# A change to a kernel

A Trainium2 kernel in raw Bass. Each change is traced through the code before it is run; then its result is given, and at the end why.

## The inputs

From the reference program:

~~~python
kernel_name = 'mk_macaron_d1_jaxref_r8_813a41'
~~~

The reference program's inputs, by name, type and shape:

~~~text
L0_attn_x: float32 [16, 512, 128]
L0_attn_Wq: float32 [128, 128]
L0_attn_bq: float32 [128]
L0_attn_Wk: float32 [128, 128]
L0_attn_bk: float32 [128]
L0_attn_Wv: float32 [128, 128]
L0_attn_bv: float32 [128]
L0_attn_Wo: float32 [128, 128]
L0_attn_bo: float32 [128]
L0_attn_head_mask: float32 [16]
L0_ffn_gate_w: float32 [8, 128]
L0_ffn_w_gate: float32 [8, 128, 176]
L0_ffn_w_up: float32 [8, 128, 176]
L0_ffn_w_down: float32 [8, 176, 128]
L0_ffn_sw_gate: float32 [128, 352]
L0_ffn_sw_up: float32 [128, 352]
L0_ffn_sw_down: float32 [352, 128]
~~~

## The kernel

This version passes the check below. Parts that the changes do not touch are left out, as marked.

~~~python
import concourse.bass as bass
from concourse import mybir
from contextlib import ExitStack
F32 = mybir.dt.float32
F32R = mybir.dt.float32r
BF16 = mybir.dt.bfloat16
ALU = mybir.AluOpType
ACT = mybir.ActivationFunctionType
AX = mybir.AxisListType
P = 128
D = 128
E, F, FS = 8, 176, 352
ROUTED, HID = E * F, E * F + FS
TILES = -(-HID // P)
RTILES = ROUTED // P
S = 512
NT = S // P
# ... lines 18 to 24 left out
PRODUCTS = ((0, 0), (0, 1), (1, 0))
# ... lines 26 to 30 left out
X_USES = ("m1", "o3", "norm", "out", "m2", "o0", "v", "x", "m3", "o1", "q", "k", "m0", "o2")
EPS = 1e-5
TOPK_EPS = 1e-20
SCALE = 2.5
# ... lines 35 to 45 left out
    def half(self, per, more=0):
        const = (self.k // 2) * per + more
        return const if isinstance(self.j, int) else self.j * per + const
    def step(self, n):
        return Turn(self.j, self.k + n)
    def of(self, dram):
        return dram[self.k] if isinstance(self.j, int) else dram[self.j * 2 + self.k]
def need(eng, sem, value):
    if isinstance(value, int) and value <= 0:
        return
    eng.wait_ge(sem, value)
# ... lines 57 to 67 left out
def setup(nc, dram, w, feed):
    with ExitStack() as ctx:
# ... lines 70 to 72 left out
        down = sb("down_full", [P, TILES, D])
        wq, wk = sb("wq_full", [P, D]), sb("wk_full", [P, D])
        wo, mask_rows = sb("wo_full", [P, D]), sb("mask_rows", [P, 1])
        selector = sb("selector_full", [PARTS * E, P])
# ... lines 77 to 82 left out
        bank = ctx.enter_context(nc.psum_tensor("p_setup", [P, S], F32))
        begin, second = Turn(0, 0), Turn(0, 1)
# ... lines 85 to 95 left out
        def _(sp):
            feed.load_in(sp, begin)
            feed.load_in(sp, second)
            sp.dma_start(w.gate_w[:], dram["gate_w_t"]).then_inc(gate_w_loaded, 16)
            sp.dma_start(w.rank[:], dram["rank"]).then_inc(rank_loaded, 16)
# ... lines 101 to 111 left out
            for dst, name in ((w.bv, "bv"), (w.bo, "bo")):
                sp.dma_start(dst[:], dram[name].rearrange("(a n) -> a n", a=1)
                             .to_broadcast([P, dram[name].shape[0]])).then_inc(attn_loaded, 16)
            sp.wait_ge(attn_loaded, 16 * 7)
        @block.tensor
        def _(pe):
            pe.wait_ge(ident_loaded, 16)
            feed.prep_transpose(pe, bank, begin)
            feed.prep_transpose(pe, bank, second)
            pe.wait_ge(gate_w_loaded, 16)
            feed.prep_logits(pe, bank, begin)
        @block.scalar
        def _(act):
# ... lines 125 to 135 left out
            feed.norm_apply(act, second)
            for n, (loaded, value, full, high, _) in enumerate(splits):
                act.wait_ge(loaded, value)
                nc.scalar.activation(high, full, ACT.Copy).then_inc(high_done, 1)
                if n == 0:
                    feed.xt_copy(act, bank, begin)
                    feed.xt_copy(act, bank, second)
# ... lines 143 to 157 left out
        def _(dve):
# ... lines 159 to 161 left out
            feed.norm_stats(dve, second)
            for part in range(3):
                feed.norm_var(dve, begin, part)
            for n, (_, _, full, high, low) in enumerate(splits):
                dve.wait_ge(high_done, n + 1)
                nc.vector.tensor_tensor(low, full, high.bitcast(F32), ALU.subtract).then_inc(low_done, 1)
                if n == 0:
# ... lines 169 to 172 left out
                    nc.vector.tensor_copy(w.selector[0:PARTS * E, :], selector[:])
                if n == 1:
                    dve.wait_ge(rank_loaded, 16)
                    for part in range(feed.EARLY_PARTS):
                        feed.route(dve, bank, begin, part)
            dve.wait_ge(attn_loaded, 16 * 7)
            nc.vector.tensor_scalar(w.wo[:], wo[:], mask_rows[:], None, ALU.mult)
            dve.wait_ge(low_done, len(splits))
class NormBuffers:
    def __init__(self, sb):
        self.stats = sb("stats", [P, NT, 6])
        self.mean_sum, self.mean_diff, self.m2 = sb("mean_sum", [P, NT]), sb("mean_diff", [P, NT]), sb("m2", [P, NT])
        self.mean, self.diff2, self.var_within = sb("mean", [P, NT]), sb("diff2", [P, NT]), sb("var_within", [P, NT])
        self.var_eps, self.rstd = sb("var_eps", [P, NT]), sb("rstd", [P, NT])
def normalisation(nc, dve, x_in, xn, n, x_in_loaded, stats_done, var_ready, rstd_ready, normed, xn_turned):
    V = nc.vector
    STEPS = 3
    def norm_stats(b):
# ... lines 191 to 193 left out
        last.then_inc(stats_done, 1)
    def norm_var(b):
        even_mean, even_m2, odd_mean, odd_m2 = (n.stats[:, :, i] for i in (1, 2, 4, 5))
        dve.wait_ge(stats_done, b.count(STEPS, 1))
        V.tensor_tensor(n.mean_sum[:], even_mean, odd_mean, ALU.add)
        V.tensor_tensor(n.mean_diff[:], even_mean, odd_mean, ALU.subtract)
        V.tensor_tensor(n.m2[:], even_m2, odd_m2, ALU.add).then_inc(stats_done, 1)
        dve.wait_ge(stats_done, b.count(STEPS, 2))
        V.tensor_scalar(n.mean[:], n.mean_sum[:], 0.5, None, ALU.mult)
        V.scalar_tensor_tensor(n.diff2[:], n.mean_diff[:], 0.25, n.mean_diff[:], ALU.mult, ALU.mult)
        V.tensor_scalar(n.var_within[:], n.m2[:], 1.0 / D, EPS, ALU.mult, ALU.add).then_inc(stats_done, 1)
        dve.wait_ge(stats_done, b.count(STEPS, 3))
        need(dve, rstd_ready, b.count(1))
        V.tensor_tensor(n.var_eps[:], n.diff2[:], n.var_within[:], ALU.add).then_inc(var_ready, 1)
    def norm_apply(b):
        dve.wait_ge(rstd_ready, b.count(1, 1))
        need(dve, xn_turned, b.count(1))
        for t in range(NT):
            last = V.tensor_scalar(xn[:, t, :], x_in[b.par][:, t, :], n.mean[:, t:t + 1],
                                   n.rstd[:, t:t + 1], ALU.subtract, ALU.mult)
        last.then_inc(normed, 1)
    return norm_stats, norm_var, norm_apply
def statistics(nc, dve, x_in, n, x_in_loaded, stats_done, var_ready, applied, steps_applied):
    V = nc.vector
    STEPS = 3
    def norm_stats(b):
# ... lines 220 to 222 left out
        last.then_inc(stats_done, 1)
    def norm_var(b):
        even_mean, even_m2, odd_mean, odd_m2 = (n.stats[:, :, i] for i in (1, 2, 4, 5))
        dve.wait_ge(stats_done, b.count(STEPS, 1))
        V.tensor_tensor(n.mean_sum[:], even_mean, odd_mean, ALU.add)
        V.tensor_tensor(n.mean_diff[:], even_mean, odd_mean, ALU.subtract)
        V.tensor_tensor(n.m2[:], even_m2, odd_m2, ALU.add).then_inc(stats_done, 1)
        dve.wait_ge(stats_done, b.count(STEPS, 2))
        need(dve, applied, b.count(steps_applied))
        V.tensor_scalar(n.mean[:], n.mean_sum[:], 0.5, None, ALU.mult)
        V.scalar_tensor_tensor(n.diff2[:], n.mean_diff[:], 0.25, n.mean_diff[:], ALU.mult, ALU.mult)
        V.tensor_scalar(n.var_within[:], n.m2[:], 1.0 / D, EPS, ALU.mult, ALU.add).then_inc(stats_done, 1)
        dve.wait_ge(stats_done, b.count(STEPS, 3))
        V.tensor_tensor(n.var_eps[:], n.diff2[:], n.var_within[:], ALU.add).then_inc(var_ready, 1)
    return norm_stats, norm_var
class AttentionFront:
    NORM_STEPS = 3
    PACK_DMA = (2 * len(PRODUCTS) + MAX_PARTS) * 16
    def __init__(self, nc, ctx, w, src):
# ... lines 242 to 245 left out
        self.x_in = pair(sb, "x_in", [P, NT, D])
        self.centred, self.xn = sb("centred", [P, NT, D]), sb("xn", [P, NT, D])
# ... lines 248 to 253 left out
        self.stats_done, self.var_ready, self.norm_step = sem("stats_done"), sem("var_ready"), sem("norm_step")
# ... lines 255 to 262 left out
    def pack_block(self, sp, b, o, c):
        part = PRODUCTS[c][o == "k"]
        sp.wait_ge((self.high_ready, self.low_ready)[part][o], b.count(1, 1))
        sp.dma_start(self.w.pack[o][b.par][c:P:STEP, :, :].bitcast(F32), (self.high, self.low)[part][o][:].bitcast(F32))\
            .then_inc(self.packed[b.par], 16)
    def clear_max_rows(self, sp, b):
        for m in range(MAX_PARTS):
            sp.dma_start(self.w.pack["q"][b.par][max_row(m):P:ROWS, :, :].bitcast(F32),
                         self.w.zero_rows[:].unsqueeze(1).to_broadcast([QUAD, NQ, S])).then_inc(self.packed[b.par], 16)
    def turn_x(self, pe, bank, b, n):
        need(pe, self.x_bank_drained, n)
        pe.wait_ge(self.norm_step, b.count(self.NORM_STEPS, self.NORM_STEPS))
        for t in range(NT):
            last = self.nc.tensor.transpose(bank[:, t * P:(t + 1) * P], self.xn[:, t, :], self.w.ident[:])
        last.then_inc(self.x_bank_filled, 1)
    def project_qk(self, pe, bank, b, weights, n):
# ... lines 279 to 281 left out
        matmul(bank[:], weights[0][:], self.xt_high[:], start=True, stop=False)
        matmul(bank[:], weights[1][:], self.xt_high[:], start=False, stop=False)
        matmul(bank[:], weights[0][:], self.xt_low[:], start=False, stop=True).then_inc(self.x_bank_filled, 1)
    def project_v(self, pe, bank, n):
        pe.wait_ge(self.x_bank_drained, n)
        for t in range(NT):
            last = self.nc.tensor.matmul(bank[:, t * P:(t + 1) * P], self.xt[:, t * P:(t + 1) * P], self.w.wv[:],
                                         start=True, stop=True)
        last.then_inc(self.x_bank_filled, 1)
    def x_copy(self, act, bank, b, n):
        act.wait_ge(self.x_bank_filled, n + 1)
        need(act, self.xt_low_ready, b.count(1))
        self.nc.scalar.activation(self.xt[:], bank[:], ACT.Copy).then_inc(self.x_bank_drained, 1)
# ... lines 295 to 297 left out
    def operand(self, act, bank, b, o, bias, n):
        act.wait_ge(self.x_bank_filled, n + 1)
        need(act, self.low_ready[o], b.count(1))
        self.nc.scalar.activation(self.full[o][:], bank[:], ACT.Identity, bias=bias[:])\
# ... lines 302 to 307 left out
    def centre(self, pool, b):
        per_row = self.norm.mean[:].unsqueeze(2).to_broadcast([P, NT, D])
        pool.wait_ge(self.var_ready, b.count(1, 1))
        self.nc.gpsimd.tensor_tensor(self.centred[:], self.x_in[b.par][:], per_row, ALU.subtract)\
            .then_inc(self.norm_step, 1)
    def root(self, pool, b):
        pool.wait_ge(self.var_ready, b.count(1, 1))
        self.nc.gpsimd.tensor_tensor(self.norm.rstd[:], self.norm.var_eps[:], self.w.minus_half[:, 0:NT], ALU.pow)\
            .then_inc(self.norm_step, 1)
    def scale(self, pool, b, turned):
        per_row = self.norm.rstd[:].unsqueeze(2).to_broadcast([P, NT, D])
        pool.wait_ge(self.norm_step, b.count(self.NORM_STEPS, 2))
        need(pool, self.x_bank_filled, turned)
        self.nc.gpsimd.tensor_tensor(self.xn[:], self.centred[:], per_row, ALU.mult).then_inc(self.norm_step, 1)
    def x_rest(self, pool, b):
        pool.wait_ge(self.xt_high_ready, b.count(1, 1))
        self.nc.gpsimd.tensor_tensor(self.xt_low[:], self.xt[:], self.xt_high[:].bitcast(F32),
                                     ALU.subtract).then_inc(self.xt_low_ready, 1)
    def operand_low(self, pool, b, o):
        pool.wait_ge(self.high_ready[o], b.count(1, 1))
        self.nc.gpsimd.tensor_tensor(self.low[o][:], self.full[o][:], self.high[o][:].bitcast(F32), ALU.subtract)\
            .then_inc(self.low_ready[o], 1)
    def values(self, dve, bank, b, n):
        w = self.w
        dve.wait_ge(self.x_bank_filled, n + 1)
        self.nc.vector.tensor_tensor(w.values[b.par][:, :, :, 0:HD],
                                     bank[:].rearrange("p (t h d) -> p t h d", t=NT, d=HD),
                                     w.bv[:].rearrange("p (h d) -> p h d", d=HD).unsqueeze(1)
                                     .to_broadcast([P, NT, HEADS, HD]), ALU.add).then_inc(self.x_bank_drained, 1)
class FeedBuffers:
    def __init__(self, nc, ctx):
# ... lines 339 to 341 left out
        self.x_in = pair(sb, "x_in", [P, NT, D])
        self.xn = pair(sb, "xn", [P, NT, D])
        self.xt = pair(sb, "xt", [P, S])
        self.xt_high, self.xt_low = pair(sb, "xt_high", [P, S], F32R), pair(sb, "xt_low", [P, S], F32R)
        self.stats = sb("stats", [P, NT2, 6])
        self.moment = {n: sb(n, [P, NT2]) for n in
                       ("mean_sum", "mean_diff", "m2", "mean", "diff2", "var_within", "var_eps", "rstd", "shift")}
        self.small = {n: sb(n, [P, NT2, E]) for n in
                      ("z", "tanh", "first_ranks", "first", "z2", "is_second", "second_ranks", "second",
                       "chosen", "denominator", "exps", "inverse", "scores", "picked", "combine", "rest")}
        self.one = {n: sb(n, [P, NT2]) for n in
                    ("top", "first_rank", "top2", "second_rank", "total", "total_inv", "sum2", "sum2_eps", "sum2_inv")}
        self.combine_parts = sb("combine_parts", [P, NT2, PARTS * E], BF16)
class Feed:
    ROUTE_PARTS = (2, 3, 3, 3, 4, 3, 4, 4)
    ROUTE_STEPS = sum(ROUTE_PARTS)
    EARLY_PARTS = 4
    STATS_STEPS = 4
    def __init__(self, nc, ctx, name, w, buffers, src):
        self.nc, self.w = nc, w
        sem = lambda n: ctx.enter_context(nc.semaphore(f"{name}_{n}"))
        pair = lambda make, n, *a: [make(f"{n}{i}", *a) for i in range(2)]
        self.x_in, self.xn, self.xt = buffers.x_in, buffers.xn, buffers.xt
        self.xt_high, self.xt_low, self.stats = buffers.xt_high, buffers.xt_low, buffers.stats
        self.moment, self.small, self.one = buffers.moment, buffers.small, buffers.one
        self.combine_parts = buffers.combine_parts
        self.x_in_loaded = pair(sem, "x_in_loaded")
        self.stats_done, self.var_ready, self.rstd_ready = sem("stats_done"), sem("var_ready"), sem("rstd_ready")
        self.shift_ready = sem("shift_ready")
        self.normed, self.xn_turned, self.xt_copied = sem("normed"), sem("xn_turned"), sem("xt_copied")
        self.xt_high_ready, self.xt_low_ready = sem("xt_high_ready"), sem("xt_low_ready")
        self.logits_ready, self.z_ready, self.tanh_ready = sem("logits_ready"), sem("z_ready"), sem("tanh_ready")
# ... lines 374 to 379 stand in the diff
    def prep_transpose(self, pe, bank, b):
        pe.wait_ge(self.normed, b.count(1, 1))
        if b.par == 0:
            need(pe, self.combine_copied, b.half(1))
        else:
            pe.wait_ge(self.xt_copied, b.count(1))
        for t in range(NT):
            last = self.nc.tensor.transpose(bank[:, t * P:(t + 1) * P], self.xn[b.par][:, t, :], self.w.ident[:])
        last.then_inc(self.xn_turned, 1)
    def prep_logits(self, pe, bank, b):
        pe.wait_ge(self.xt_copied, b.count(1, 2))
        for t in range(2 * NT):
            half, cols = t // NT, slice(t % NT * P, (t % NT + 1) * P)
            last = self.nc.tensor.matmul(bank[:, t * E:(t + 1) * E], self.xt[half][:, cols],
                                    self.w.gate_w[:], start=True, stop=True)
        last.then_inc(self.logits_ready, 1)
    def norm_apply(self, act, b):
        act.wait_ge(self.shift_ready, b.half(1, 1))
        need(act, self.xn_turned, b.count(1, -1))
        for t in range(NT):
            at = b.par * NT + t
            last = self.nc.scalar.activation(self.xn[b.par][:, t, :], self.x_in[b.par][:, t, :], ACT.Identity,
                                        bias=self.moment["shift"][:, at:at + 1], scale=self.moment["rstd"][:, at:at + 1])
        last.then_inc(self.normed, 1)
    def xt_copy(self, act, bank, b):
        act.wait_ge(self.xn_turned, b.count(1, 1))
        need(act, self.logits_ready, b.half(1))
        need(act, self.xt_low_ready, b.count(1, -1))
        self.nc.scalar.activation(self.xt[b.par][:], bank[:], ACT.Copy).then_inc(self.xt_copied, 1)
    def xt_split(self, act, b):
        act.wait_ge(self.xt_copied, b.count(1, 1))
        self.nc.scalar.activation(self.xt_high[b.par][:], self.xt[b.par][:], ACT.Copy).then_inc(self.xt_high_ready, 1)
    def tanh(self, act, b):
        act.wait_ge(self.z_ready, b.half(1, 1))
        self.nc.scalar.activation(self.small["tanh"][:], self.small["z"][:], ACT.Tanh, scale=0.5).then_inc(self.tanh_ready, 1)
    def rstd_duo(self, pool, b):
        pool.wait_ge(self.var_ready, b.half(1, 1))
        need(pool, self.normed, b.count(1))
        self.nc.gpsimd.tensor_tensor(self.moment["rstd"][:], self.moment["var_eps"][:], self.w.minus_half[:],
                                ALU.pow).then_inc(self.rstd_ready, 1)
    def xt_rest(self, pool, b):
        pool.wait_ge(self.xt_high_ready, b.count(1, 1))
        self.nc.gpsimd.tensor_tensor(self.xt_low[b.par][:], self.xt[b.par][:], self.xt_high[b.par][:].bitcast(F32),
                                ALU.subtract).then_inc(self.xt_low_ready, 1)
    def norm_stats(self, dve, b):
        V = self.nc.vector
        dve.wait_ge(self.x_in_loaded[b.par], b.half(16, 16))
# ... lines 427 to 460 stand in the diff
            done[0] += 1
            dve.wait_ge(self.route_step, b.half(self.ROUTE_STEPS, done[0]))
# ... lines 463 to 509 stand in the diff
    NT2 = 2 * NT
    with ExitStack() as ctx:
        sb = lambda n, shape, dt=F32: ctx.enter_context(nc.sbuf_tensor(f"{name}_{n}", shape, dt))
        pb = lambda n, shape=(P, S): ctx.enter_context(nc.psum_tensor(f"{name}_{n}", list(shape), F32))
        sem = lambda n: ctx.enter_context(nc.semaphore(f"{name}_{n}"))
        pair = lambda make, n, *a: [make(f"{n}{i}", *a) for i in range(2)]
        x_res = pair(sb, "x_res", [P, NT, D])
        x_out = pair(sb, "x_out", [P, NT, D])
        combine_t = sb("combine_t", [P, 2, S], BF16)
        silu = pair(sb, "silu", [P, S])
        gated = pair(sb, "gated", [P, S])
        hidden = [sb(f"hidden{i}", [P, S]) for i in range(RING)]
        hid_high = [sb(f"hid_high{i}", [P, S], F32R) for i in range(RING)]
        hid_low = [sb(f"hid_low{i}", [P, S], F32R) for i in range(RING)]
        yt = sb("yt", [P, S])
        p_gate, p_up = pair(pb, "p_gate"), pair(pb, "p_up")
        p_spread = pb("p_spread")
        p_y = pair(pb, "p_y")
        p_prep = pb("p_prep")
        x_res_loaded, stored = pair(sem, "x_res_loaded"), pair(sem, "stored")
        zeroed = sem("zeroed")
        gate_ready, up_ready, spread_ready = sem("gate_ready"), sem("up_ready"), sem("spread_ready")
        silu_ready, gated_ready, weighted_ready = sem("silu_ready"), sem("gated_ready"), sem("weighted_ready")
        high_ready, low_ready, down_done = sem("high_ready"), sem("low_ready"), sem("down_done")
        y_copied, y_turned, out_ready = sem("y_copied"), sem("y_turned"), sem("out_ready")
        xt_high, xt_low = feed.xt_high, feed.xt_low
        xt_low_ready, combine_turned, combine_copied = feed.xt_low_ready, feed.combine_turned, feed.combine_copied
        src_b = src.rearrange("(b p t) d -> b p t d", p=P, t=NT)
# ... lines 538 to 546 left out
        def _(sp):
            def batch(b, first, last):
# ... lines 549 to 562 left out
                if not first:
# ... lines 564 to 572 left out
        def _(pe):
# ... lines 574 to 577 left out
            def prep_combine(b):
                pe.wait_ge(feed.route_step, b.half(feed.ROUTE_STEPS, feed.ROUTE_STEPS))
                out = p_prep[:].bitcast(BF16)
                for t in range(NT2):
                    last = nc.tensor.transpose(out[0:PARTS * E, t * P:(t + 1) * P],
# ... lines 583 to 592 left out
            def spread(b):
                need(pe, weighted_ready, b.count(RTILES))
                pe.wait_ge(combine_copied, b.half(1, 1))
# ... lines 596 to 609 left out
            def batch(b, first, last):
                pe.wait_ge(xt_low_ready, b.count(1, 1))
                for f in range(TILES):
# ... lines 613 to 615 left out
                    elif not first:
                        down(b.step(-1), TILES + f - LAG)
                    if f == (1 if first else 0):
                        if first:
                            prep_combine(b)
                        spread(b)
                    if f == 4 and not first:
                        final_transpose(b.step(-1))
                    if followed(b) and b.par == 0:
                        if f == 8:
                            feed.prep_transpose(pe, p_prep, b.step(2))
                        if f == 11:
                            feed.prep_transpose(pe, p_prep, b.step(3))
                    if followed(b) and b.par == 1:
                        if f == 0:
                            feed.prep_logits(pe, p_prep, b.step(1))
# ... lines 632 to 634 left out
            def front_piece(at):
                c, d = following
                if at == 10:
                    pe.wait_ge(combine_copied, NB // 2)
                    front.turn_x(pe, p_prep, c, 0)
                if at == 15:
                    front.project_qk(pe, p_prep, c, w.wq, 1)
                if at == 17:
                    front.project_qk(pe, p_prep, c, w.wk, 2)
                if at == 18:
                    front.project_v(pe, p_prep, 3)
                if at == 20:
                    front.turn_x(pe, p_prep, d, 4)
                if at == 25:
                    front.project_qk(pe, p_prep, d, w.wq, 5)
                if at == 26:
                    front.project_qk(pe, p_prep, d, w.wk, 6)
# ... lines 652 to 658 left out
        def _(act):
            def combine_copy(b):
                act.wait_ge(combine_turned, b.half(1, 1))
                need(act, spread_ready, b.count(1))
                nc.scalar.activation(combine_t[0:PARTS * E, :, :].rearrange("p b s -> p (b s)"),
                                     p_prep[:].bitcast(BF16)[0:PARTS * E, :], ACT.Copy).then_inc(combine_copied, 1)
# ... lines 665 to 674 left out
                    act.wait_ge(gated_ready, b.count(TILES, f + 1))
                need(act, down_done, b.count(TILES, f + 1 - RING))
                nc.scalar.activation(hid_high[s][0:n, :], hidden[s][0:n, :], ACT.Copy).then_inc(high_ready, 1)
            def y_copy(b):
                act.wait_ge(down_done, b.count(TILES, TILES))
                need(act, y_turned, b.count(1))
                nc.scalar.activation(yt[:], p_y[b.par][:], ACT.Copy).then_inc(y_copied, 1)
            def batch(b, first, last):
                for f in range(TILES):
                    silu_tile(b, f)
                    if first and f == 1:
                        combine_copy(b)
                    if f > 0:
                        high_tile(b, f - 1)
                    elif not first:
                        high_tile(b.step(-1), TILES - 1)
                    if f == 3 and not first:
                        y_copy(b.step(-1))
                    if f == 5 and not last:
                        need(act, up_ready, b.step(1).count(TILES, -TILES))
                        feed.xt_split(act, b.step(1))
                    if followed(b) and b.par == 0:
                        if f == 6:
                            feed.norm_apply(act, b.step(2))
                        if f == 8:
                            feed.norm_apply(act, b.step(3))
                        if f == 9:
                            feed.xt_copy(act, p_prep, b.step(2))
                        if f == 12:
                            feed.xt_copy(act, p_prep, b.step(3))
                    if followed(b) and b.par == 1:
                        if f == 3:
                            feed.tanh(act, b.step(1))
                        if f == 12:
                            combine_copy(b.step(1))
                    front_piece(front_slot(b, f))
            def front_piece(at):
                c, d = following
                if at == 11:
                    front.x_copy(act, p_prep, c, 0)
                if at == 12:
                    front.x_split(act, 0)
                if at == 16:
                    front.operand(act, p_prep, c, "q", w.bq, 1)
                if at == 17:
                    front.operand_high(act, c, "q", 1)
                if at == 18:
                    front.operand(act, p_prep, c, "k", w.bk, 2)
                if at == 19:
                    front.operand_high(act, c, "k", 2)
                if at == 21:
                    front.x_copy(act, p_prep, d, 4)
                if at == 22:
                    front.x_split(act, 4)
                if at == 25:
                    front.operand(act, p_prep, d, "q", w.bq, 5)
                if at == 26:
                    front.operand_high(act, d, "q", 5)
                if at == 27:
                    front.operand(act, p_prep, d, "k", w.bk, 6)
            feed.tanh(act, Turn(0, 0))
            all_batches(act, batch)
            high_tile(Turn(0, NB - 1), TILES - 1)
            if front:
# ... lines 739 to 741 left out
        def _(pool):
            def low_tile(b, f):
                n, s = width(f), slot(b, f)
                pool.wait_ge(high_ready, b.count(TILES, f + 1))
                nc.gpsimd.tensor_tensor(hid_low[s][0:n, :], hidden[s][0:n, :],
                                        hid_high[s][0:n, :].bitcast(F32), ALU.subtract).then_inc(low_ready, 1)
            def batch(b, first, last):
                for f in range(TILES):
                    if f > 0:
                        low_tile(b, f - 1)
                    elif not first:
# ... lines 753 to 758 left out
            def front_piece(at):
# ... lines 760 to 764 left out
                if at == 8:
                    front.scale(pool, c, 0)
# ... lines 767 to 772 left out
                if at == 16:
                    front.scale(pool, d, 1)
# ... lines 775 to 788 left out
        def _(dve):
            V = nc.vector
            def gated_tile(b, f):
                n, s = width(f), slot(b, f)
                dve.wait_ge(silu_ready, b.count(TILES, f + 1))
                dve.wait_ge(up_ready, b.count(TILES, f + 1))
                if f < RTILES:
                    out = gated[f % 2]
                else:
                    need(dve, low_ready, b.count(TILES, f + 1 - RING))
                    out = hidden[s]
                V.tensor_tensor(out[0:n, :], silu[f % 2][0:n, :], p_up[f % 2][0:n, :], ALU.mult).then_inc(gated_ready, 1)
            def weighted_tile(b, f):
                dve.wait_ge(gated_ready, b.count(TILES, f + 1))
                dve.wait_ge(spread_ready, b.count(1, 1))
                need(dve, low_ready, b.count(TILES, f + 1 - RING))
                V.tensor_tensor(hidden[slot(b, f)][:], gated[f % 2][:], p_spread[:], ALU.mult).then_inc(weighted_ready, 1)
            def residual(b):
                dve.wait_ge(y_turned, b.count(1, 1))
                dve.wait_ge(x_res_loaded[b.par], b.half(16, 16))
                need(dve, stored[b.par], b.half(16))
                V.scalar_tensor_tensor(x_out[b.par][:], p_y[b.par][:].rearrange("p (t d) -> p t d", d=D), 0.5,
                                       x_res[b.par][:], ALU.mult, ALU.add).then_inc(out_ready, 1)
            def batch(b, first, last):
                for f in range(TILES):
                    if 0 < f <= RTILES:
                        weighted_tile(b, f - 1)
                    gated_tile(b, f)
                    if f == 5 and not first:
                        residual(b.step(-1))
                    if followed(b) and b.par == 0:
# ... lines 820 to 831 stand in the diff
                if at == 2:
                    front_stats(c)
                if at == 3:
                    front_var(c)
                if at == 11:
                    front_stats(d)
                if at == 13:
                    front_var(d)
                if at == 19:
                    front.values(dve, p_prep, c, 3)
            if front:
                front_stats, front_var = statistics(nc, dve, front.x_in, front.norm, front.x_in_loaded,
                                                    front.stats_done, front.var_ready, front.norm_step,
                                                    front.NORM_STEPS)
            for part in range(feed.EARLY_PARTS, len(feed.ROUTE_PARTS)):
                feed.route(dve, p_prep, Turn(0, 0), part)
            all_batches(dve, batch)
            residual(Turn(0, NB - 1))
def attention(nc, w, front, feed, src, dst):
    UNITS = NQ * NT
    AHEAD = 8
    PAIRS = 2 * UNITS
    RING = 4 * QUAD
    MAX_DMA = MAX_PARTS * 16
    MAX_SPLIT = MAX_PARTS
    inv_sqrt = 1.0 / HD ** 0.5
    with ExitStack() as ctx:
        sb = lambda n, shape, dt=F32: ctx.enter_context(nc.sbuf_tensor(f"attn_{n}", shape, dt))
        pb = lambda n, shape=(P, S): ctx.enter_context(nc.psum_tensor(f"attn_{n}", list(shape), F32))
        sem = lambda n: ctx.enter_context(nc.semaphore(f"attn_{n}"))
        pair = lambda make, n, *a: [make(f"{n}{i}", *a) for i in range(2)]
        x_res = pair(sb, "x_res", [P, NT, D])
        x_bias = sb("x_bias", [P, NT, D])
        x_out = pair(sb, "x_out", [P, NT, D])
# ... lines 866 to 869 left out
        exps = [sb(f"exps{i}", [P, 2, S]) for i in range(RING // 2)]
        o_raw = pair(sb, "o_raw", [P, S])
        sums_inv = sb("sums_inv", [P, NT, QUAD])
        o_norm = sb("o_norm", [P, NT, D])
# ... lines 874 to 942 left out
        def _(pe):
# ... lines 944 to 966 left out
            def times_values(b, u):
# ... lines 968 to 975 left out
                for h in range(QUAD):
                    last = nc.tensor.matmul(p_o[h * COLS:(h + 1) * COLS, :],
                                            values[b.par][:, t, g * QUAD + h, :],
                                            exps[(2 * u + h // 2) % len(exps)][:, h % 2, :], start=t == 0, stop=t == NT - 1,
# ... lines 980 to 1024 left out
            def pieces(b, u, is_first, is_last):
# ... lines 1026 to 1035 left out
                if u == 5:
                    turn_max(b, 2, uses(b, "m2"))
# ... lines 1038 to 1055 left out
                if u == 14:
                    if is_last:
                        pe.wait_ge(feed.z_ready, 1)
# ... lines 1059 to 1081 left out
        def _(act):
# ... lines 1083 to 1087 left out
            def exponential(b, n):
                act.wait_ge(exp_tile, b.count(PAIRS, n + 1))
                need(act, pv_done, b.count(UNITS, (n - len(exps)) // 2 + 1))
                nc.scalar.activation(exps[n % len(exps)][:], score_bank("exp", b, n)[:], ACT.Exp, scale=inv_sqrt)\
# ... lines 1092 to 1117 left out
            def pieces(b, u, half, is_first):
# ... lines 1119 to 1128 left out
                if now == (5, 1):
                    copy_max(b, 2, uses(b, "m2"))
# ... lines 1131 to 1156 left out
        def _(pool):
            G = nc.gpsimd
            def split_max(b, g, turned):
# ... lines 1160 to 1162 left out
                G.tensor_tensor(out[:, 0, :, :], neg_max[g % 2][:], w.zeros[:], ALU.add).then_inc(max_split, 1)
                pool.wait_ge(max_split, b.count(MAX_SPLIT * NQ, MAX_SPLIT * g + 1))
                G.tensor_tensor(out[:, 1, :, :], neg_max[g % 2][:], out[:, 0, :, :].bitcast(F32), ALU.subtract)\
# ... lines 1166 to 1172 left out
            def add_bias(b, drained):
                pool.wait_ge(x_res_loaded[b.par], b.half(16, 16))
                need(pool, x_bank_drained, drained)
                G.tensor_tensor(x_bias[:], x_res[b.par][:], w.bo[:].unsqueeze(1).to_broadcast([P, NT, D]),
                                ALU.add).then_inc(bias_ready, 1)
            def batch(b, is_first, is_last):
# ... lines 1179 to 1183 left out
                if there(e):
                    front.centre(pool, e)
                    front.root(pool, e)
                    front.scale(pool, e, 5 if is_first else uses(a, "x") + 1)
                split_max(b, 2, uses(a, "m0") + 1 if not is_first else FIRST_USES.index("m0") + 1)
                add_bias(b, 0 if is_first else uses(b, "out") + 1)
                pack_max(b, 2, uses(b, "m2") + 1)
# ... lines 1191 to 1196 left out
                if there(c):
                    split_max(c, 0, uses(b, "m2") + 1)
# ... lines 1199 to 1209 left out
        def _(dve):
            V = nc.vector
            norm_stats, norm_var = statistics(nc, dve, front.x_in, front.norm, front.x_in_loaded,
                                              front.stats_done, front.var_ready, front.norm_step,
                                              front.NORM_STEPS)
            def take_max(b, u, half):
# ... lines 1216 to 1221 left out
                V.tensor_reduce(neg_max[g % 2][:, j:j + 2, t], score_bank("max", b, n)[:], AX.X, ALU.max,
# ... lines 1223 to 1226 left out
            def normalise(b, g, n):
                quads = p_x[:].rearrange("p (t h c) -> p t h c", t=NT, c=COLS)
                dve.wait_ge(x_bank_filled, n + 1)
                V.reciprocal(sums_inv[:], quads[:, :, :, HD]).then_inc(sums_inverted, 1)
                dve.wait_ge(sums_inverted, b.count(NQ, g + 1))
                out = o_norm[:, :, g * QUAD * HD:(g + 1) * QUAD * HD].rearrange("p t (h d) -> p t h d", d=HD)
                V.tensor_tensor(out, quads[:, :, :, 0:HD], sums_inv[:].unsqueeze(3)
                                .to_broadcast([P, NT, QUAD, HD]), ALU.mult).then_inc(x_bank_drained, 1)
            def residual(b, n):
# ... lines 1236 to 1238 left out
                V.tensor_tensor(x_out[b.par][:], p_x[:].rearrange("p (t d) -> p t d", d=D), x_bias[:],
                                ALU.add).then_inc(x_bank_drained, 1)
# ... lines 1241 to 1250 left out
            def feed_pieces(now):
# ... lines 1252 to 1256 left out
                if now in steps:
                    feed.norm_var(dve, following[0], steps[now])
                if now[0] in (12, 13):
                    feed.route(dve, p_x, following[0], 2 * (now[0] - 12) + now[1])
            def pieces(b, now, is_first):
                a, c, e = b.step(-1), b.step(1), b.step(2)
                if there(e):
                    if now == (2, 0):
                        norm_stats(e)
                    if now == (3, 0):
                        norm_var(e)
# ... lines 1268 to 1287 left out
class Weights:
    def __init__(self, nc, ctx):
        sb = lambda name, shape, dt=F32: ctx.enter_context(nc.sbuf_tensor(name, shape, dt))
        both = lambda name, shape: [sb(f"{name}_high", shape, F32R), sb(f"{name}_low", shape, F32R)]
        self.gate, self.up = both("gate", [P, HID]), both("up", [P, HID])
        self.down = both("down", [P, TILES, D])
        self.wq, self.wk = both("wq", [P, D]), both("wk", [P, D])
        self.wv, self.wo = sb("wv", [P, D]), sb("wo", [P, D])
        self.bq, self.bk, self.bv, self.bo = sb("bq", [P, 1]), sb("bk", [P, 1]), sb("bv", [P, D]), sb("bo", [P, D])
        self.gate_w = sb("gate_w", [P, E])
        self.rank = sb("rank", [P, NT, E])
# ... lines 1299 to 1305 left out
def program(nc, dram, out):
    after_ffn = nc.dram_tensor("after_ffn", [NB * S, D], F32, kind="Internal").ap()
    after_attn = nc.dram_tensor("after_attn", [NB * S, D], F32, kind="Internal").ap()
# ... lines 1309 to 1314 left out
        feed = Feed(nc, ctx, "ffn1", w, buffers, x)
# ... lines 1316 to 1320 left out
def kernel(**inputs):
# ... lines 1322 to 1333 left out
    arrays["rank"] = np.ascontiguousarray(np.broadcast_to(np.arange(E, 0, -1, dtype=np.float32), (P, NT, E)))
    tile_units = P // E
    units = lambda a: a.reshape(E, -1, RTILES, tile_units, a.shape[-1])
    by_tile = lambda a: units(a.transpose(0, 2, 1)[:, None]).transpose(4, 2, 0, 3, 1).reshape(D, ROUTED)
    arrays |= {"w_gate": by_tile(data["w_gate"]), "w_up": by_tile(data["w_up"]),
               "w_down": data["w_down"].reshape(E, RTILES, tile_units, D).transpose(0, 2, 1, 3).reshape(P, RTILES, D)}
    expert = np.arange(P) // tile_units
    arrays["selector"] = (np.arange(PARTS * E)[:, None] % E == expert[None, :]).astype(np.float32)
# ... lines 1342 to 1345 left out
    out = nc.dram_tensor("out", (NB, S, D), F32, kind="ExternalOutput").ap()
# ... lines 1347 to 1349 left out
~~~

## The check

Each version is built for the chip and then run in the instruction-level simulator with its race detector on. The run must end, and the outputs must be finite and agree with the reference within bounds. A version can fail by a data race, a semaphore race, a deadlock, NaN or inf, wrong values, a read of memory that it has not written, or a refusal by the build. The simulator fills memory that was never written with NaN and refuses most reads of bytes that still belong to an earlier tile. The race detector takes semaphore waits and drains, with what follows from them, as order. Queue order serves between TensorE's matmuls and transposes, except in the row-tile case below; on another engine it does not order a compute instruction's write after an earlier compute instruction's read, whatever the distance. It also counts as data races, when nothing orders them, two engines on one PSUM bank and 32-partition quadrant, reads included; two matmuls from different row tiles of one tiling mode into one bank and quadrant; and two Pool instructions in which different Q7 cores both read or both write the same 16 partitions, the cores being counted from each operand's start partition. A wait on an engine's compute instruction covers its earlier compute instructions. Most reads of SBUF or PSUM bytes last written under another tensor's name are refused, padding included.

## Change 1, to the kernel above

~~~diff
--- before.py
+++ after.py
@@ -374,6 +374,20 @@
         self.route_step = sem("route_step")
         self.combine_turned, self.combine_copied = sem("combine_turned"), sem("combine_copied")
         self.src_b = src.rearrange("(b p t) d -> b p t d", p=P, t=NT)
+    WIDE_IN_BANK = {"z": 1, "z2": 2, "is_second": 3, "second": 4, "chosen": 5, "denominator": 6, "inverse": 3,
+                    "combine": 2, "rest": 1}
+    NARROW_IN_BANK = {"first_rank": 0, "second_rank": 1, "total_inv": 2, "sum2": 3, "sum2_inv": 4,
+                      "mean_sum": 5, "m2": 6, "mean": 7, "var_within": 0}
+    def wide(self, name, bank):
+        if bank is None or name not in self.WIDE_IN_BANK:
+            return self.small[name][:]
+        at = self.WIDE_IN_BANK[name] * 2 * NT * E
+        return bank[:, at:at + 2 * NT * E].rearrange("p (t e) -> p t e", e=E)
+    def narrow(self, name, bank):
+        if bank is None or name not in self.NARROW_IN_BANK:
+            return (self.one[name] if name in self.one else self.moment[name])[:]
+        at = 7 * 2 * NT * E + self.NARROW_IN_BANK[name] * 2 * NT
+        return bank[:, at:at + 2 * NT]
     def load_in(self, sp, b):
         need(sp, self.normed, b.count(1, -1))
         sp.dma_start(self.x_in[b.par][:], b.of(self.src_b)).then_inc(self.x_in_loaded[b.par], 16)
@@ -427,34 +441,37 @@
         for t in range(NT):
             last = V.bn_stats(self.stats[:, b.par * NT + t, :], self.x_in[b.par][:, t, :])
         last.then_inc(self.stats_done, 1)
-    def norm_var(self, dve, b, part):
-        V, m = self.nc.vector, self.moment
+    def norm_var(self, dve, b, part, kept=None):
+        V, m = self.nc.vector, lambda name: self.narrow(name, kept)
         even_mean, even_m2, odd_mean, odd_m2 = (self.stats[:, :, i] for i in (1, 2, 4, 5))
         if part == 0:
             dve.wait_ge(self.stats_done, b.half(self.STATS_STEPS, 2))
-            V.tensor_tensor(m["mean_sum"][:], even_mean, odd_mean, ALU.add)
-            V.tensor_tensor(m["mean_diff"][:], even_mean, odd_mean, ALU.subtract)
-            V.tensor_tensor(m["m2"][:], even_m2, odd_m2, ALU.add).then_inc(self.stats_done, 1)
+            if kept is not None:
+                need(dve, self.combine_copied, b.half(1))
+            V.tensor_tensor(m("mean_sum"), even_mean, odd_mean, ALU.add)
+            V.tensor_tensor(m("mean_diff"), even_mean, odd_mean, ALU.subtract)
+            V.tensor_tensor(m("m2"), even_m2, odd_m2, ALU.add).then_inc(self.stats_done, 1)
         if part == 1:
             dve.wait_ge(self.stats_done, b.half(self.STATS_STEPS, 3))
             need(dve, self.shift_ready, b.half(1))
-            V.tensor_scalar(m["mean"][:], m["mean_sum"][:], 0.5, None, ALU.mult)
-            V.scalar_tensor_tensor(m["diff2"][:], m["mean_diff"][:], 0.25, m["mean_diff"][:], ALU.mult, ALU.mult)
-            V.tensor_scalar(m["var_within"][:], m["m2"][:], 1.0 / D, EPS, ALU.mult, ALU.add
+            V.tensor_scalar(m("mean"), m("mean_sum"), 0.5, None, ALU.mult)
+            V.scalar_tensor_tensor(m("diff2"), m("mean_diff"), 0.25, m("mean_diff"), ALU.mult, ALU.mult)
+            V.tensor_scalar(m("var_within"), m("m2"), 1.0 / D, EPS, ALU.mult, ALU.add
                             ).then_inc(self.stats_done, 1)
             dve.wait_ge(self.stats_done, b.half(self.STATS_STEPS, 4))
             need(dve, self.rstd_ready, b.half(1))
-            V.tensor_tensor(m["var_eps"][:], m["diff2"][:], m["var_within"][:], ALU.add).then_inc(self.var_ready, 1)
+            V.tensor_tensor(m("var_eps"), m("diff2"), m("var_within"), ALU.add).then_inc(self.var_ready, 1)
         if part == 2:
             dve.wait_ge(self.rstd_ready, b.half(1, 1))
             need(dve, self.normed, b.count(1))
-            V.scalar_tensor_tensor(m["shift"][:], m["mean"][:], -1.0, m["rstd"][:], ALU.mult, ALU.mult
+            V.scalar_tensor_tensor(m("shift"), m("mean"), -1.0, m("rstd"), ALU.mult, ALU.mult
                                    ).then_inc(self.shift_ready, 1)
-    def route(self, dve, bank, b, part):
-        V, one = self.nc.vector, self.one
-        per_token = lambda a: a[:].unsqueeze(2).to_broadcast([P, 2 * NT, E])
+    def route(self, dve, bank, b, part, kept=None):
+        V = self.nc.vector
+        wide, narrow = (lambda name: self.wide(name, kept)), (lambda name: self.narrow(name, kept))
+        per_token = lambda a: a.unsqueeze(2).to_broadcast([P, 2 * NT, E])
         logits = bank[:, 0:2 * NT * E].rearrange("p (t e) -> p t e", e=E)
-        z, rank = self.small["z"], self.w.rank[:, 0:1, :].to_broadcast([P, 2 * NT, E])
+        z, rank = wide("z"), self.w.rank[:, 0:1, :].to_broadcast([P, 2 * NT, E])
         done = [sum(self.ROUTE_PARTS[:part])]
         def step(instruction):
             instruction.then_inc(self.route_step, 1)
@@ -463,47 +480,49 @@
         if part == 0:
             dve.wait_ge(self.logits_ready, b.half(1, 1))
             need(dve, self.tanh_ready, b.half(1))
-            step(V.tensor_reduce(one["top"][:], logits, AX.X, ALU.max))
-            V.tensor_tensor(z[:], logits, per_token(one["top"]), ALU.subtract).then_inc(self.z_ready, 1)
+            step(V.tensor_reduce(narrow("top"), logits, AX.X, ALU.max))
+            if kept is not None:
+                V.tensor_tensor(z, logits, per_token(narrow("top")), ALU.subtract)
+            V.tensor_tensor(self.small["z"][:], logits, per_token(narrow("top")), ALU.subtract).then_inc(self.z_ready, 1)
             dve.wait_ge(self.z_ready, b.half(1, 1))
-            step(V.scalar_tensor_tensor(self.small["first_ranks"][:], z[:], 0.0, rank, ALU.is_equal, ALU.mult))
+            step(V.scalar_tensor_tensor(wide("first_ranks"), z, 0.0, rank, ALU.is_equal, ALU.mult))
         if part == 1:
-            step(V.tensor_reduce(one["first_rank"][:], self.small["first_ranks"][:], AX.X, ALU.max))
-            step(V.tensor_tensor(self.small["first"][:], rank, per_token(one["first_rank"]), ALU.is_equal))
-            step(V.scalar_tensor_tensor(self.small["z2"][:], self.small["first"][:], -3e38, z[:], ALU.mult, ALU.add))
+            step(V.tensor_reduce(narrow("first_rank"), wide("first_ranks"), AX.X, ALU.max))
+            step(V.tensor_tensor(wide("first"), rank, per_token(narrow("first_rank")), ALU.is_equal))
+            step(V.scalar_tensor_tensor(wide("z2"), wide("first"), -3e38, z, ALU.mult, ALU.add))
         if part == 2:
-            step(V.tensor_reduce(one["top2"][:], self.small["z2"][:], AX.X, ALU.max))
-            step(V.tensor_tensor(self.small["is_second"][:], self.small["z2"][:], per_token(one["top2"]), ALU.is_equal))
-            step(V.tensor_tensor(self.small["second_ranks"][:], self.small["is_second"][:], rank, ALU.mult))
+            step(V.tensor_reduce(narrow("top2"), wide("z2"), AX.X, ALU.max))
+            step(V.tensor_tensor(wide("is_second"), wide("z2"), per_token(narrow("top2")), ALU.is_equal))
+            step(V.tensor_tensor(wide("second_ranks"), wide("is_second"), rank, ALU.mult))
         if part == 3:
-            step(V.tensor_reduce(one["second_rank"][:], self.small["second_ranks"][:], AX.X, ALU.max))
-            step(V.tensor_tensor(self.small["second"][:], rank, per_token(one["second_rank"]), ALU.is_equal))
-            step(V.tensor_tensor(self.small["chosen"][:], self.small["first"][:], self.small["second"][:], ALU.add))
+            step(V.tensor_reduce(narrow("second_rank"), wide("second_ranks"), AX.X, ALU.max))
+            step(V.tensor_tensor(wide("second"), rank, per_token(narrow("second_rank")), ALU.is_equal))
+            step(V.tensor_tensor(wide("chosen"), wide("first"), wide("second"), ALU.add))
         if part == 4:
             dve.wait_ge(self.tanh_ready, b.half(1, 1))
-            step(V.tensor_scalar(self.small["denominator"][:], self.small["tanh"][:], -1.0, 1.0, ALU.mult, ALU.add))
-            step(V.reciprocal(self.small["inverse"][:], self.small["denominator"][:]))
-            step(V.scalar_tensor_tensor(self.small["exps"][:], self.small["tanh"][:], 1.0, self.small["inverse"][:],
+            step(V.tensor_scalar(wide("denominator"), wide("tanh"), -1.0, 1.0, ALU.mult, ALU.add))
+            step(V.reciprocal(wide("inverse"), wide("denominator")))
+            step(V.scalar_tensor_tensor(wide("exps"), wide("tanh"), 1.0, wide("inverse"),
                                         ALU.add, ALU.mult))
-            step(V.tensor_reduce(one["total"][:], self.small["exps"][:], AX.X, ALU.add))
+            step(V.tensor_reduce(narrow("total"), wide("exps"), AX.X, ALU.add))
         if part == 5:
-            step(V.reciprocal(one["total_inv"][:], one["total"][:]))
-            step(V.tensor_tensor(self.small["scores"][:], self.small["exps"][:], per_token(one["total_inv"]), ALU.mult))
-            step(V.tensor_tensor(self.small["picked"][:], self.small["scores"][:], self.small["chosen"][:], ALU.mult))
+            step(V.reciprocal(narrow("total_inv"), narrow("total")))
+            step(V.tensor_tensor(wide("scores"), wide("exps"), per_token(narrow("total_inv")), ALU.mult))
+            step(V.tensor_tensor(wide("picked"), wide("scores"), wide("chosen"), ALU.mult))
         parts = [self.combine_parts[:, :, i * E:(i + 1) * E] for i in range(PARTS)]
-        cw, rest = self.small["combine"], self.small["rest"]
+        cw, rest = wide("combine"), wide("rest")
         if part == 6:
-            step(V.tensor_reduce(one["sum2"][:], self.small["picked"][:], AX.X, ALU.add))
-            step(V.tensor_scalar(one["sum2_eps"][:], one["sum2"][:], TOPK_EPS, None, ALU.add))
-            step(V.reciprocal(one["sum2_inv"][:], one["sum2_eps"][:]))
-            step(V.scalar_tensor_tensor(cw[:], self.small["picked"][:], SCALE, per_token(one["sum2_inv"]),
+            step(V.tensor_reduce(narrow("sum2"), wide("picked"), AX.X, ALU.add))
+            step(V.tensor_scalar(narrow("sum2_eps"), narrow("sum2"), TOPK_EPS, None, ALU.add))
+            step(V.reciprocal(narrow("sum2_inv"), narrow("sum2_eps")))
+            step(V.scalar_tensor_tensor(cw, wide("picked"), SCALE, per_token(narrow("sum2_inv")),
                                         ALU.mult, ALU.mult))
         if part == 7:
             need(dve, self.combine_turned, b.half(1))
-            step(V.tensor_copy(parts[0], cw[:]))
-            step(V.tensor_tensor(rest[:], cw[:], parts[0], ALU.subtract))
-            step(V.tensor_copy(parts[1], rest[:]))
-            step(V.tensor_tensor(parts[2], rest[:], parts[1], ALU.subtract))
+            step(V.tensor_copy(parts[0], cw))
+            step(V.tensor_tensor(rest, cw, parts[0], ALU.subtract))
+            step(V.tensor_copy(parts[1], rest))
+            step(V.tensor_tensor(parts[2], rest, parts[1], ALU.subtract))
 def ffn(nc, name, w, feed, src, dst, front=None):
     LAG = 3
     RING = 4
@@ -820,12 +839,12 @@
                         if f < 2:
                             feed.norm_stats(dve, b.step(2 + f))
                         if f in (2, 3):
-                            feed.norm_var(dve, b.step(2), f - 2)
+                            feed.norm_var(dve, b.step(2), f - 2, p_prep)
                         if f == 5:
-                            feed.norm_var(dve, b.step(2), 2)
+                            feed.norm_var(dve, b.step(2), 2, p_prep)
                     if followed(b) and b.par == 1:
                         if 2 <= f < 2 + len(feed.ROUTE_PARTS):
-                            feed.route(dve, p_prep, b.step(1), f - 2)
+                            feed.route(dve, p_prep, b.step(1), f - 2, p_prep)
                     front_piece(front_slot(b, f))
             def front_piece(at):
                 c, d = following
~~~

### Trace

1. The diff, hunk by hunk.
- Feed gains `WIDE_IN_BANK`, `NARROW_IN_BANK`, `wide` and `narrow`, which map some scratch values to columns of a PSUM bank.
- `norm_var` gains `kept`. mean_sum, m2, mean and var_within may go to the bank, with a new `need(dve, self.combine_copied, b.half(1))`.
- `route` gains `kept`. z, z2, is_second, second, chosen, denominator, inverse, combine, rest, first_rank, second_rank, total_inv, sum2 and sum2_inv may go to the bank. A second write of z is added.
- The ffn `batch` on VectorE passes `p_prep` as `kept` at three calls.

2. Column bounds. `2 * NT * E` is 64 and `2 * NT` is 8. Wide slots 1 to 6 take columns 64 to 447, and logits keep 0 to 63. Narrow slots start at 448, and slot 7 ends at 512. The bank is [P, 512] fp32, so every view fits in 2 KiB and wide never meets narrow.

3. Do values sharing a slot overlap in life?
- Slot 1: z is last read by z2 in part 1; rest is written in part 7.
- Slot 2: z2 is last read by is_second in part 2; combine is written in part 6.
- Slot 3: is_second is last read by second_ranks in part 2; inverse is written in part 4.
- Narrow 0: var_within belongs to the norm phase and first_rank to routing.

Every routing step is followed by `dve.wait_ge(self.route_step, ...)`, so each reader has completed before a later step writes. For narrow 0 the phases need a link, taken up in steps 6 and 7.

4. PSUM operands. The Trainium skill's PSUM page says a VectorE instruction may take only one tensor input from PSUM; the second would read as zeros. The main instructions with `kept` set (of those left out, mean_diff reads stats as mean_sum does, the second write of z reads what the first does, and the rest read one tensor each):
- mean_sum and m2 read stats in SBUF. mean reads mean_sum; diff2 reads mean_diff twice, and mean_diff is in no map, so SBUF. var_within reads m2. var_eps reads diff2 (SBUF) and var_within (PSUM). shift reads mean (PSUM) and rstd (SBUF).
- z: logits (PSUM), top (SBUF). first_ranks: z, rank (SBUF). first: rank, first_rank (PSUM). z2: first (SBUF), z.
- is_second: z2, top2 (SBUF). second_ranks: is_second, rank. second: rank, second_rank. chosen: first (SBUF), second.
- inverse reads denominator alone. exps: tanh (SBUF), inverse. scores: exps (SBUF), total_inv. picked: scores (SBUF), chosen.
- sum2_eps reads sum2. combine: picked (SBUF), sum2_inv. rest: combine, parts[0] (SBUF). parts[2]: rest, parts[1] (SBUF).

No instruction has two PSUM inputs. All PSUM outputs are fp32, so the write-dtype rule is met.

5. Do other engines still find their operands? ScalarE's `tanh` reads `self.small["z"]`, and part 0 still writes that tensor with `then_inc(self.z_ready, 1)`. The bank copy is issued before it, so waiting on z_ready covers both writes before first_ranks reads the bank z. Pool's `rstd_duo` reads var_eps and writes rstd; ScalarE's `norm_apply` reads shift and rstd. None is in `NARROW_IN_BANK`, so GpSimd never gets a PSUM operand.

6. Norm phase, first trip: b = Turn(0,0), so VectorE at f == 2 handles step(2), k = 2, and `b.half(1)` is 1. ScalarE's `combine_copy` at f == 1 reads p_prep and raises combine_copied to 1. It waits for combine_turned from PE's `prep_combine`, which waits for all 26 route steps; those are issued by VectorE before `all_batches`. No cycle results. For a middle trip, j = 1 gives a need of 4, met by `combine_copy(b.step(1))` at f == 12 of the preceding odd batch. That count also places the bank writes after PE's transposes and after previous routing reads: route_step, then combine_turned, then combine_copied. Narrow 0 is closed in this direction.

The printed lines show no PE or ScalarE use of p_prep between that copy and f == 8 of the even batch: `spread` takes combine_t and p_spread, and `final_transpose` is an elided body whose result is read from p_y.

7. End of the norm phase. mean must survive from f == 3 to f == 5. Next PE write is `prep_transpose(pe, p_prep, b.step(2))`. It waits normed at `b.count(1, 1)`; `norm_apply` waits `shift_ready` at `b.half(1, 1)`; shift_ready is raised by the very instruction that reads mean, issued last. A wait on it covers the earlier var_eps read too. So PE overwrites the bank only after VectorE has finished with it, and neither a race nor a bank conflict follows. The second transpose waits xt_copied, and both are full overwrites whose results ScalarE copies out.

Inside the phase, stats_done at 3 separates mean_sum and m2 from their readers, stats_done at 4 separates var_within from var_eps, and rstd_ready stands before shift; rstd follows var_ready, raised after mean.

8. Routing phase, b odd. PE's `prep_logits` at f == 0 waits for both xt_copied counts, so both ScalarE reads of p_prep are over. Its matmuls use start=True, which clears bits and not data, and all precede logits_ready. Part 0 waits `logits_ready` before the first bank touch, so the new write of z at columns 64 to 127 is ordered after PE and ScalarE. It is also after the norm reads, through normed and xn_turned.

Parts 1 to 7 run at f == 3 to 9. Could PE or ScalarE touch the bank meanwhile? `prep_combine` waits route_step at the full count. ROUTE_PARTS sums to 26, part 0 still makes two `step` calls, and no part changes its count. ScalarE's `combine_copy(b.step(1))` waits combine_turned. PE's call position stands in left-out lines 632 to 634, but the wait inside the function orders it wherever it sits. The last step reads rest and raises the final route_step, so the transpose overwrites dead data.

9. Callers without `kept`. Setup runs norm parts 0 to 2 and route parts 0 to 3 in SBUF, and the ffn prologue runs parts 4 to 7 with `kept` None too. chosen is thus written and read under `small`. Attention's calls are likewise unchanged. Within ffn, all eight parts of one half share `p_prep`, and so do all three norm parts, so no value is written to one place and read from another.

10. Last batches. The changed calls are guarded by `followed(b)`, whose body is left out. `front_piece` at 10 waits `combine_copied` at NB // 2, after the last routing; a front use earlier than that is not printed for p_prep. VectorE's own `front_stats` and `front_var` use front.norm in SBUF.

11. Build side. `narrow` and `wide` return APs; `per_token` now drops its own `[:]`, and every call passes an AP. The slice with rearrange has the form already used for logits. All names fall in `small`, `one` or `moment`. SBUF does not grow.

12. Weighing. No fault stands. The riskiest new access is the norm write of mean_sum, m2 and later mean in p_prep, since that bank also serves the combine copy. It is closed ahead by `need(dve, self.combine_copied, b.half(1))` and behind by `act.wait_ge(self.shift_ready, b.half(1, 1))`. The arithmetic is unchanged. The forecast is a pass, with the remaining doubt in elided lines.

Verdict before the run: it passes the check (chance of passing: 90 in 100).

### Result

The version passed the check. It also gave the right result on a Trainium2 chip.

## Why change 1 passed

A near version failed with a data race:

~~~text
PsumBankConflict: PSUM bank conflict (core 0): Activation READ(ffn1_p_prep) and the earlier DVE WRITE(ffn1_p_prep) both use PSUM bank 7, partitions 0-31, and nothing orders them: the earlier instruction is DVE instruction #106 and engine Activation is only synchronized with DVE instructions through #104.
Prior Instruction I-3475 : DVE TensorReduce out=[dt.float32@ffn1_p_prep_set+448:[[512, 128], [1, 8]]] in=[dt.float32@feed_first_ranks_set:[[64, 128], [8, 8], [1, 8]]] op=AluOpType.max axis=AxisListType.X  update:S[ffn1_route_step]++1
[cut]
~~~

From that version to this one:

~~~diff
--- before.py
+++ after.py
@@ -375,5 +375,6 @@
         self.combine_turned, self.combine_copied = sem("combine_turned"), sem("combine_copied")
         self.src_b = src.rearrange("(b p t) d -> b p t d", p=P, t=NT)
-    WIDE_IN_BANK = {"z": 1, "z2": 2, "is_second": 3, "second": 4, "chosen": 5, "tanh": 6, "combine": 2, "rest": 1}
+    WIDE_IN_BANK = {"z": 1, "z2": 2, "is_second": 3, "second": 4, "chosen": 5, "denominator": 6, "inverse": 3,
+                    "combine": 2, "rest": 1}
     NARROW_IN_BANK = {"first_rank": 0, "second_rank": 1, "total_inv": 2, "sum2": 3, "sum2_inv": 4,
                       "mean_sum": 5, "m2": 6, "mean": 7, "var_within": 0}
@@ -423,7 +424,7 @@
         act.wait_ge(self.xt_copied, b.count(1, 1))
         self.nc.scalar.activation(self.xt_high[b.par][:], self.xt[b.par][:], ACT.Copy).then_inc(self.xt_high_ready, 1)
-    def tanh(self, act, b, kept=None):
+    def tanh(self, act, b):
         act.wait_ge(self.z_ready, b.half(1, 1))
-        self.nc.scalar.activation(self.wide("tanh", kept), self.wide("z", kept), ACT.Tanh, scale=0.5).then_inc(self.tanh_ready, 1)
+        self.nc.scalar.activation(self.small["tanh"][:], self.small["z"][:], ACT.Tanh, scale=0.5).then_inc(self.tanh_ready, 1)
     def rstd_duo(self, pool, b):
         pool.wait_ge(self.var_ready, b.half(1, 1))
@@ -481,5 +482,7 @@
             need(dve, self.tanh_ready, b.half(1))
             step(V.tensor_reduce(narrow("top"), logits, AX.X, ALU.max))
-            V.tensor_tensor(z, logits, per_token(narrow("top")), ALU.subtract).then_inc(self.z_ready, 1)
+            if kept is not None:
+                V.tensor_tensor(z, logits, per_token(narrow("top")), ALU.subtract)
+            V.tensor_tensor(self.small["z"][:], logits, per_token(narrow("top")), ALU.subtract).then_inc(self.z_ready, 1)
             dve.wait_ge(self.z_ready, b.half(1, 1))
             step(V.scalar_tensor_tensor(wide("first_ranks"), z, 0.0, rank, ALU.is_equal, ALU.mult))
@@ -721,5 +724,5 @@
                     if followed(b) and b.par == 1:
                         if f == 3:
-                            feed.tanh(act, b.step(1), p_prep)
+                            feed.tanh(act, b.step(1))
                         if f == 12:
                             combine_copy(b.step(1))
~~~

The easiest place to break was the softmax step on ScalarE. While VectorE runs `route` with `kept` set, it writes routing scratch into `p_prep` step after step, so any ScalarE access to that bank needs an order against every one of those writes.

In this version `tanh` reads `self.small["z"][:]` and writes `self.small["tanh"][:]`, both in SBUF. Part 0 feeds it with the second write, `V.tensor_tensor(self.small["z"][:], ...).then_inc(self.z_ready, 1)`. ScalarE's later bank use, `combine_copy`, waits `combine_turned`, which follows PE's wait for all route steps.

The near version had `feed.tanh(act, b.step(1), p_prep)`, reading `self.wide("z", kept)`. Its wait on `z_ready` covered VectorE only up to the z write. The message names ScalarE's read of `ffn1_p_prep` against TensorReduce #106, writing at column 448 from first_ranks: the `first_rank` step of part 1. ScalarE was synchronized only through #104. The columns differ, but the bank and quadrant are the same.

The deciding rule, one PSUM bank and quadrant for one engine at a time unless ordered, is stated by the check, the message and the Trainium skill's PSUM page, which measured collisions on trn2. This version also gave the right result on the chip; the near version on the chip is not run.

The trace in hindsight. Step 5 decided it: it finds ScalarE's `tanh` reading `self.small["z"]`, written by the instruction that raises `z_ready`. It treats this as finding operands, and step 8 adds that ScalarE's next bank use waits for `combine_turned`; together they close the real risk, though bank conflict over `tanh` is never named. Step 12 ranks the norm write as riskiest, while the near failure lay in routing. Recounts hold: 26 route steps, wide columns 64 to 447, narrow from 448 to 511, at most one PSUM input per instruction. Step 6 leaned on the left-out body of `final_transpose`, step 8 on lines 632 to 634, step 10 on `followed` and unprinted front code; the pass settles those doubts for the simulated run.

To carry over. When VectorE scratch moves into a shared PSUM bank, list every ScalarE and TensorE access to that bank during the phase and check that each is ordered against all the VectorE accesses, reads included, not only the write of the value it reads, since the conflict is per bank and quadrant.
